# A change to a kernel

A Trainium2 kernel in Tile for eight cores. Each change is traced through the code before it is run; then its result is given, and at the end why.

## The inputs

From the reference program:

~~~python
kernel_name = 'mk_adaln_ffn_d1_seqx_r4_637a3e'
_drawn_inputs = setup_float32
def setup_float32(seed: int=0):
    np.random.seed(seed)
    _w = jnp.asarray
    def _rec_inputs():
        import jax
        import jax.numpy as jnp
        _rk = jax.random.key(0)
        x = -0.000125 + 0.9999 * jax.random.normal(jax.random.fold_in(_rk, 1), (32, 64, 256), jnp.float32)
        _lenS = 64 - jax.random.randint(jax.random.fold_in(_rk, 7), (32,), 0, max(1, 64 // 4) + 1, jnp.int32)
        _lenS2 = 64 - jax.random.randint(jax.random.fold_in(_rk, 8), (32,), 0, max(1, 64 // 4) + 1, jnp.int32)
        cond_1024 = jax.random.uniform(jax.random.fold_in(_rk, 11), (32, 256), jnp.float32, 0.0, 0.999927)
        return (x, cond_1024)
    x, cond_1024 = _rec_inputs()
    def _L0_cond_setup():
        import jax, jax.numpy as jnp
        import numpy as np
        DT = 0.001
        key = jax.random.key(0)
        k1, k2 = jax.random.split(key)
        inputs = jax.random.normal(k1, (16, 512, 256), dtype=jnp.float32)
        initial_state = jax.random.uniform(k2, (16, 256), dtype=jnp.float32)
        return {'inputs': inputs, 'initial_state': initial_state}
    _L0_cond_all = _L0_cond_setup()
    _L0_cond_in = {k: v for k, v in _L0_cond_all.items() if k in ()}
    del _L0_cond_all
    def _L0_ffn_setup():
        import jax, jax.numpy as jnp
        import numpy as np
        HID, FFN, E, K = (256, 1024, 8, 2)
        CAP_FACTOR = 1.25
        key = jax.random.key(0)
        k1, k2, k3, k4 = jax.random.split(key, 4)
        B, T = (4, 512)
        x = jax.random.normal(k1, (B, T, HID), dtype=jnp.float32)
        router_w = jax.random.normal(k2, (E, HID), dtype=jnp.float32) * 0.02
        w1 = jax.random.normal(k3, (E, HID, FFN), dtype=jnp.float32) * 0.02
        w2 = jax.random.normal(k4, (E, FFN, HID), dtype=jnp.float32) * 0.02
        return {'x': x, 'router_w': router_w, 'w1': w1, 'w2': w2}
    _L0_ffn_all = _L0_ffn_setup()
    _L0_ffn_in = {k: v for k, v in _L0_ffn_all.items() if k in ('router_w', 'w1', 'w2')}
    del _L0_ffn_all
    return {'x': x, 'cond_1024': cond_1024, 'L0_ffn_router_w': _L0_ffn_in['router_w'], 'L0_ffn_w1': _L0_ffn_in['w1'], 'L0_ffn_w2': _L0_ffn_in['w2']}
def setup_float32(seed=0):
    import zlib
    import numpy as np
    out = dict(_drawn_inputs(seed))
    spreads = {}
    factors = {}
    for name, (base, spread) in spreads.items():
        noise = np.random.default_rng([zlib.crc32(name.encode()), seed]).standard_normal(out[name].shape)
        drawn = base * np.exp(spread * noise) if base else spread * noise
        out[name] = jnp.asarray(drawn.astype(out[name].dtype))
    for name, factor in factors.items():
        out[name] = (out[name] * factor).astype(out[name].dtype)
    return out
def setup_inputs():
    return {k: jnp.asarray(v).astype(jnp.bfloat16) for k, v in setup_float32(0).items()}
~~~

## The kernel

This version passes the check below.

~~~python
import numpy as np
import ml_dtypes
import concourse.bass as bass
from concourse import mybir
from concourse.kernels.custom_comms import mesh
BF = mybir.dt.bfloat16
F32 = mybir.dt.float32
I32 = mybir.dt.int32
I8 = mybir.dt.int8
U32 = mybir.dt.uint32
ALU = mybir.AluOpType
ACT = mybir.ActivationFunctionType
AX = mybir.AxisListType
R = 8
J = 16
H = 256
F = 1024
CAP = 640
BIG = 2.0**100
EARLY = 64
OFF = 256
FIX = float(2**24)
RATE = float(np.float32(0.001)) * FIX
G = [list(range(R))]
def input_shard_spec():
    eight = ("core_a", "core_b", "hbm")
    return {
        "x": (eight, None, None),
        "cond_1024": (eight, None),
        "L0_ffn_w1": (eight, None, None),
        "L0_ffn_w2": (eight, None, None),
    }
def _bf(a):
    return np.ascontiguousarray(a.astype(ml_dtypes.bfloat16))
def _tables():
    p = np.arange(128)
    ident = np.eye(128)
    upper = p[:, None] <= p[None, :]
    iota_e = np.tile(np.arange(8), (128, 2))
    iota_j = np.tile(np.arange(1, J + 1) - OFF, (128, 8))
    mine = p[:, None] // J == np.arange(8)[None, :]
    before = p[None, :8] < p[:, None] // J
    token = np.stack([p + 1, p + 129], 1)
    tokens = np.tile(np.arange(1, 257), (128, 1))
    return _bf(np.concatenate([upper - OFF * ident, upper, iota_e, iota_j, mine, before, token, tokens], 1))
def kernel(tc, ins, outs):
    nc = tc.nc
    x, cond, rw = ins["x"], ins["cond_1024"], ins["L0_ffn_router_w"]
    w1, w2 = ins["L0_ffn_w1"], ins["L0_ffn_w2"]
    out = outs[0]
    ov = out.rearrange("(s g b) t h -> (b t) s g h", s=R, g=2)
    V, A, P, T, S = nc.vector, nc.scalar, nc.gpsimd, nc.tensor, nc.sync
    tables = _tables()
    t1 = nc.inline_tensor(tables, name="t1")
    with tc.sbuf_pool(name="sb", bufs=1) as sb, tc.psum_pool(name="ps", bufs=8) as ps:
        def bank(shape, dtype, name):
            return ps.tile(shape, dtype, name=name, tag="bank")
        xs = sb.tile([128, 2, H], BF, name="xs")
        c1 = sb.tile([128, tables.shape[1]], BF, name="c1")
        one = sb.tile([128, 128], BF, name="one")
        cr = sb.tile([128, H], BF, name="cr")
        w1s = sb.tile([128, 2, F], BF, name="w1s")
        w2s = sb.tile([128, 8, H], BF, name="w2s")
        cd = sb.tile([128, H], BF, name="cd")
        tri = sb.tile([128, 65], BF, name="tri")
        ind = sb.tile([128, 2, 65], BF, name="ind")
        ident = [sb.tile([128, 128], BF, name=f"ident{i}") for i in range(2)]
        rwt = [sb.tile([128, 2, 10], BF, name=f"rwt{i}") for i in range(2)]
        void = sb.tile([128, 10], BF, name="eight")
        toks = sb.tile([128, 9], F32, name="toks")
        A.preload_act_table(ACT.Gelu)
        V.memset(cr[:], 0.0)
        V.memset(one[:], 1.0)
        S.dma_start(out=xs[:], in_=x.rearrange("(g b) t h -> (b t) g h", b=2))
        A.dma_start(out=cd[:], in_=cond[:, :].unsqueeze(0).to_broadcast([32, 4, H]))
        S.dma_start(out=cr[0:R], in_=rw[:, :])
        A.dma_start(out=c1[:], in_=t1[:])
        third = ((0, 3), (3, 6), (6, 8))
        for a, b in third:
            S.dma_start(out=w1s[:, :, a * 128 : b * 128], in_=w1[0, :, a * 128 : b * 128].rearrange("(k p) f -> p k f", p=128))
        for a, b in third:
            S.dma_start(out=w2s[:, a:b], in_=w2[0, a * 128 : b * 128].rearrange("(k p) h -> p k h", p=128))
        V.memset(tri[:], 1.0)
        V.memset(toks[:], 0.0)
        V.memset(ind[:], 1000.0)
        for i in range(2):
            V.memset(ident[i][:], 1.0 - 2 * i)
            V.memset(rwt[i][:], (2 * i - 1) * BIG)
        V.memset(void[:, 0:8], 0.0)
        V.memset(void[:, 8:10], BIG / 256)
        def select(t, pattern, base, mult, op):
            P.affine_select(t, t, pattern, op, 0.0, base=base, channel_multiplier=mult)
        half = [slice(b * 64, b * 64 + 64) for b in range(2)]
        for b in range(2):
            select(tri[half[b]], [[1, 65]], -1, -1, ALU.is_ge)
        for b in range(2):
            select(ind[half[b]], [[-2, 2], [0, 65]], -b, 1, ALU.is_equal)
        for i in range(2):
            select(ident[i][:], [[-1, 128]], 0, 1, ALU.is_equal)
        upoff, upper = (c1[:, i * 128 : (i + 1) * 128] for i in range(2))
        ones = one[:]
        iota_e = c1[:, 256:272].rearrange("p (k e) -> p k e", k=2)
        iota_j = c1[:, 272:400].rearrange("p (e j) -> p e j", e=8)
        mine = c1[:, 400:408]
        before = c1[:, 408:416]
        token = c1[:, 416:418]
        tokens = c1[:, 418:674]
        xall = [sb.tile([128, R, H], BF, name=f"xall{g}") for g in range(2)]
        cntr = sb.tile([128, R, 2], BF, name="cntr")
        tokr = sb.tile([128, R, 9], F32, name="tokr")
        info = sb.tile([128, 3], BF, name="info")
        xr = [sb.tile([128, R, J], BF, name=f"xr{k}") for k in range(2)]
        sall = sb.tile([128, R, 256], BF, name="sall")
        pieces = ((0, 1), (1, 1), (2, 1), (3, 2), (5, 2), (7, 1))
        yall = [sb.tile([128, n, H], BF, name=f"yall{s}") for s, n in pieces]
        ysrc = [yall[i][:, s, :] for i, (s0, n) in enumerate(pieces) for s in range(n)]
        o = sb.tile([128, R, 2, H], BF, name="o")
        def expert(xr, early, gates):
            ht = sb.tile([128, 8, 128], BF, name="ht")
            groups = ((0, 2), (2, 2), (4, 2), (6, 1), (7, 1))
            h1 = [bank([128, fs, 128], F32, "h1") for f0, fs in groups]
            def up(i, k):
                f0, fs = groups[i]
                for f in range(fs):
                    fo = (f0 + f) * 128
                    T.matmul(h1[i][:, f, :], lhsT=w1s[:, k, fo : fo + 128], rhs=xr[k][:], start=k == 0 and f == 0, stop=k == 1 and f == fs - 1)
            for i, (f0, fs) in enumerate(groups):
                up(i, 0)
                up(i, 1)
                A.activation(ht[:, f0 : f0 + fs, :], h1[i][:], ACT.Gelu, scale=1000.0)
            early()
            gs = gates()
            ysend = sb.tile([128, H], BF, name="ysend")
            cut = (0, 96, H)
            y = [bank([128, cut[c + 1] - cut[c]], F32, "y") for c in range(2)]
            for f in range(8):
                for c in (1, 0):
                    T.matmul(y[c][:], lhsT=ht[:, f, :], rhs=w2s[:, f, cut[c] : cut[c + 1]], start=f == 0, stop=f == 7)
            A.mul(ysend[:, 0 : cut[1]], y[0][:], gs)
            V.tensor_tensor(out=ysend[:, cut[1] : H], in0=y[1][:], in1=gs.to_broadcast([128, H - cut[1]]), op=ALU.mult)
            return ysend
        def dispatch(stok, d):
            xsend = [sb.tile([128, 8, J], BF, name=f"xsend{k}") for k in range(2)]
            xt = [[bank([128, 4, J], F32, "xt") for h in range(2)] for k in range(2)]
            for g in (1, 0):
                for k in range(2):
                    for h in range(2):
                        T.matmul(xt[k][h][:], lhsT=stok[:, g, k * 128 : (k + 1) * 128], rhs=d[:, g, h * 4 : h * 4 + 4].rearrange("p e j -> p (e j)"), start=g == 1, stop=g == 0)
            for k in range(2):
                A.copy(xsend[k][:, 0:4], xt[k][0][:])
                V.tensor_copy(xsend[k][:, 4:8], xt[k][1][:])
            return xsend
        with tc.manual_schedule(engines={mybir.EngineType.PE, mybir.EngineType.DVE, mybir.EngineType.Activation}):
            with tc.collective(
                replica_groups=G, shared_outs=[xall[0][:], xall[1][:], cntr[:], tokr[:], info[:], xr[0][:], xr[1][:], *(y[:] for y in yall)], sems=3 + len(pieces)
            ) as cc:
                junk = bank([128, 128], F32, "junk")
                def warm(n):
                    for _ in range(n):
                        T.matmul(junk[:], lhsT=one[:], rhs=one[:], start=True, stop=True)
                lg = [bank([128, 10], F32, f"lg{g}") for g in range(2)]
                warm(18)
                for g in range(2):
                    T.matmul(lg[g][:], lhsT=one[:], rhs=void[:], start=True, stop=False)
                rx = sb.tile([128, 2, H], BF, name="rx")
                for g in range(2):
                    V.tensor_scalar(out=rx[:, g], in0=xs[:, g], scalar1=0.0, scalar2=None, op0=ALU.max)
                cum = [[bank([128, 2, 65], F32, f"cum{g}{b}") for b in range(2)] for g in range(2)]
                for g in range(2):
                    for k in range(2):
                        for b in range(2):
                            T.matmul(cum[g][b][:, k], lhsT=rx[half[b], g, k * 128 : (k + 1) * 128], rhs=tri[half[b]], start=k == 0, stop=False)
                for chunks in (((0, 0), (1, 1)), ((1, 0), (0, 1))):
                    for k in range(2):
                        for g, b in chunks:
                            T.matmul(cum[g][b][:, k], lhsT=cd[half[b], k * 128 : (k + 1) * 128], rhs=ind[half[b], g], start=False, stop=k == 1)
                warm(0)
                crt = bank([128, 2, R], F32, "crt")
                for k in range(2):
                    T.matmul(crt[:, k, :], lhsT=cr[:, k * 128 : (k + 1) * 128], rhs=ident[0][:, 0:R], start=True, stop=True)
                warm(5)
                st = sb.tile([128, 2, 128], BF, name="st")
                fl = sb.tile([128, 2, 2, 65], BF, name="fl")
                c24 = [sb.tile([128, 2, 2, 65], I32, name=f"c24_{g}") for g in range(2)]
                top = [c[:].bitcast(I8).rearrange("p b k (t q) -> p b k t q", q=4)[:, :, :, :, 3] for c in c24]
                for b in range(2):
                    V.tensor_scalar(out=c24[0][:, b], in0=cum[0][b][:], scalar1=RATE, scalar2=None, op0=ALU.mult)
                for b in (1, 0):
                    A.mul(c24[1][:, b], cum[1][b][:], RATE)
                for i in range(2):
                    A.mul(rwt[i][:, :, 0:8], crt[:], 1.0 - 2 * i)
                P.tensor_copy(fl[:, 1], top[1][:, 1])
                A.copy(fl[:, 0], top[1][:, 0])
                for b in range(2):
                    V.tensor_tensor(out=st[:, :, half[b]], in0=top[0][:, b, :, 1:65], in1=top[0][:, b, :, 0:64], op=ALU.subtract)
                cc.remote_dma_broadcast_einops(xall[0][0:EARLY], xs[0:EARLY, 0, :], remote_sem=cc.sems[2], repeat="R p c -> S p R c")
                stok = sb.tile([128, 2, H], BF, name="stok")
                stp = [bank([128, 2, 128], BF if g == 0 else F32, f"stp{g}") for g in range(2)]
                for i in range(2):
                    for k in range(2):
                        T.matmul(lg[1][half[1]], lhsT=fl[:, 1, k, 1 - i : 65 - i], rhs=rwt[i][:, k], start=False, stop=i == k == 1)
                for k in range(2):
                    T.matmul(lg[0][half[0]], lhsT=st[:, k, half[0]], rhs=rwt[0][:, k], start=False, stop=k == 1)
                for i in range(2):
                    for k in range(2):
                        T.matmul(lg[1][half[0]], lhsT=fl[:, 0, k, 1 - i : 65 - i], rhs=rwt[i][:, k], start=False, stop=i == k == 1)
                for k in range(2):
                    T.matmul(lg[0][half[1]], lhsT=st[:, k, half[1]], rhs=rwt[0][:, k], start=False, stop=k == 1)
                for k in range(2):
                    for i in range(2):
                        for b in (1, 0):
                            T.matmul(stp[1][half[b], k], lhsT=fl[:, b, k, 1 - i : 65 - i], rhs=ident[i][:], start=i == 0, stop=i == 1)
                for k in range(2):
                    T.transpose(stp[0][:, k, :], st[:, k, :], ident[0][:])
                warm(2)
                mx = sb.tile([128, 2, 8], F32, name="mx")
                mi = sb.tile([128, 2, 8], U32, name="mi")
                oh = [sb.tile([128, 16], BF, name=f"oh{g}") for g in range(2)]
                oha = [sb.tile([128, 16], BF, name=f"oha{g}") for g in range(2)]
                dm = sb.tile([128, 2, 1], F32, name="dm")
                th = sb.tile([128, 2, 1], F32, name="th")
                gate = sb.tile([128, 2, 2], F32, name="gate")
                og = sb.tile([128, 2, 16], BF, name="og")
                def onehot(out, index):
                    V.tensor_tensor(out=out[:].rearrange("p (k e) -> p k e", k=2), in0=iota_e, in1=index.unsqueeze(2).to_broadcast([128, 2, 8]), op=ALU.is_equal)
                for g in (1, 0):
                    V.max(mx[:, g, :], lg[g][:])
                for g in (1, 0):
                    V.max_index(mi[:, g, :], mx[:, g, :], lg[g][:])
                for g in (1, 0):
                    onehot(oha[g], mi[:, g, 0:2])
                P.tensor_tensor(out=dm[:], in0=mx[:, :, 0:1], in1=mx[:, :, 1:2], op=ALU.subtract)
                for g in (1, 0):
                    A.copy(stok[:, g], stp[g][:].rearrange("p k h -> p (k h)"))
                A.activation(th[:], dm[:], ACT.Tanh, scale=500.0)
                pos = [bank([128, 8], F32, f"pos{g}") for g in range(2)]
                d = sb.tile([128, 2, 8, J], BF, name="d")
                for g in (1, 0):
                    todo = [(ones, 1, k) for k in range(2) if g == 0] + [(upoff, g, k) for k in range(2)]
                    for i, (m, gg, k) in enumerate(todo):
                        T.matmul(pos[g][:], lhsT=m, rhs=oha[gg][:, k * 8 : k * 8 + 8], start=i == 0, stop=i == len(todo) - 1)
                warm(4)
                for g in (1, 0):
                    V.tensor_tensor(out=d[:, g], in0=iota_j, in1=pos[g][:].unsqueeze(2).to_broadcast([128, 8, J]), op=ALU.is_equal)
                ml = sb.tile([128, 2, 2], U32, name="ml")
                V.tensor_scalar(out=ml[:], in0=mi[:, :, 0:2], scalar1=7, scalar2=None, op0=ALU.bitwise_and)
                for g in range(2):
                    onehot(oh[g], ml[:, g])
                P.tensor_scalar(out=gate[:, :, 0:1], in0=th[:], scalar1=0.5, scalar2=0.5, op0=ALU.mult, op1=ALU.add)
                P.tensor_scalar(out=gate[:, :, 1:2], in0=th[:], scalar1=-0.5, scalar2=0.5, op0=ALU.mult, op1=ALU.add)
                for g in range(2):
                    P.tensor_tensor(
                        out=og[:, g].rearrange("p (k e) -> p k e", k=2), in0=oh[g][:].rearrange("p (k e) -> p k e", k=2), in1=gate[:, g].unsqueeze(2).to_broadcast([128, 2, 8]), op=ALU.mult
                    )
                xsend = dispatch(stok, d)
                for k in range(2):
                    cc.remote_dma_broadcast_einops(xr[k][:], xsend[k][:], remote_sem=cc.sems[(0, 8)[k]], rearrange="R p S j -> S p R j")
                ti = bank([128, 1], F32, "ti")
                for g in range(2):
                    T.matmul(ti[:], lhsT=d[:, g].rearrange("p e j -> p (e j)"), rhs=token[:, g : g + 1], start=g == 0, stop=g == 1)
                pp = bank([128, 2, 16], F32, "pp")
                T.matmul(pp[:, 0, :], lhsT=upper, rhs=oh[0][:], start=True, stop=True)
                T.matmul(pp[:, 1, :], lhsT=ones, rhs=oh[0][:], start=True, stop=False)
                T.matmul(pp[:, 1, :], lhsT=upper, rhs=oh[1][:], start=False, stop=True)
                cnt = bank([128, 24], F32, "cnt")
                for g in range(2):
                    T.matmul(cnt[:, 0:16], lhsT=ones, rhs=oh[g][:], start=g == 0, stop=g == 1)
                for i in range(4):
                    T.matmul(cnt[0:1, 16:24], lhsT=ones[:, 0:1], rhs=oha[i // 2][:, i % 2 * 8 : i % 2 * 8 + 8], start=i == 0, stop=i == 3)
                A.copy(toks[:, 0:1], ti[:])
                cnts = sb.tile([128, 16], BF, name="cnts")
                V.tensor_copy(cnts[:].rearrange("p (e k) -> p e k", k=2), cnt[:, 0:16].rearrange("p (k e) -> p e k", k=2))
                V.tensor_scalar(out=toks[0:1, 1:9], in0=cnt[0:1, 16:24], scalar1=float(J), scalar2=None, op0=ALU.is_gt)
                cc.remote_dma_broadcast_einops(cntr[:], cnts[:].rearrange("p (e k) -> p e k", k=2), remote_sem=cc.sems[1], rearrange="R p S k -> S p R k")
                cc.remote_dma_broadcast_einops(tokr[:], toks[:], remote_sem=cc.sems[1], repeat="R p c -> S p R c")
                pk = sb.tile([128, 2, 16], BF, name="pk")
                for g in range(2):
                    V.tensor_tensor(out=pk[:, g], in0=pp[:, g], in1=oh[g][:], op=ALU.mult)
                warm(8)
                inf = bank([128, 3, 8], F32, "inf")
                parts = [[og[:, g, k * 8 : k * 8 + 8] for g in range(2) for k in range(2)]] + [[pk[:, g, k * 8 : k * 8 + 8] for g in range(2)] for k in range(2)]
                for c, part in enumerate(parts):
                    for i, p in enumerate(part):
                        T.matmul(inf[:, c, :], lhsT=d[:, i * 2 // len(part)].rearrange("p e j -> p (e j)"), rhs=p, start=i == 0, stop=i == len(part) - 1)
                infm = sb.tile([128, 3, 8], F32, name="infm")
                V.tensor_tensor(out=infm[:], in0=inf[:], in1=mine.unsqueeze(1).to_broadcast([128, 3, 8]), op=ALU.mult)
                infs = sb.tile([128, 3, 1], BF, name="infs")
                with nc.allow_low_precision("one of the eight terms is not zero"):
                    V.reduce_sum(out=infs[:], in_=infm[:], axis=AX.X)
                cc.remote_dma_broadcast_einops(xall[0][EARLY:128], xs[EARLY:128, 0, :], remote_sem=cc.sems[2], repeat="R p c -> S p R c")
                cc.remote_dma_broadcast_einops(info[:], infs[:].rearrange("p c o -> p (c o)"), remote_sem=cc.sems[2], rearrange="R (S j) c -> S (R j) c", sizes={"j": J})
                cc.remote_dma_broadcast_einops(xall[1][:], xs[:, 1, :], remote_sem=cc.sems[3], repeat="R p c -> S p R c")
                for k in range(2):
                    cc.wait_inc(cc.sems[(0, 8)[k]], 16, acquire=[xr[k][:]])
                cc.wait_inc(cc.sems[1], 32, acquire=[cntr[:], tokr[:]])
                cc.wait_inc(cc.sems[2], 48, acquire=[info[:], xall[0][:]])
                rem = sb.tile([128, 2], F32, name="rem")
                def scatter(r):
                    V.tensor_scalar(out=sall[:, r], in0=tokens, scalar1=tokr[:, r, 0:1], scalar2=None, op0=ALU.is_equal)
                def room():
                    offr = sb.tile([128, 2, R], F32, name="offr")
                    off = sb.tile([128, 2, 1], F32, name="off")
                    V.tensor_tensor(out=offr[:], in0=cntr[:].rearrange("p r k -> p k r"), in1=before.unsqueeze(1).to_broadcast([128, 2, R]), op=ALU.mult)
                    V.reduce_sum(out=off[:], in_=offr[:], axis=AX.X)
                    V.tensor_scalar(out=rem[:], in0=off[:].rearrange("p k o -> p (k o)"), scalar1=-1.0, scalar2=float(CAP), op0=ALU.mult, op1=ALU.add)
                    V.tensor_scalar(out=rem[:], in0=rem[:], scalar1=0.0, scalar2=None, op0=ALU.max)
                    scatter(0)
                def gates():
                    fit = sb.tile([128, 2], F32, name="fit")
                    V.tensor_tensor(out=fit[:], in0=info[:, 1:3], in1=rem[:], op=ALU.is_le)
                    gs = sb.tile([128, 1], F32, name="gs")
                    V.scalar_tensor_tensor(out=gs[:], in0=fit[:, 0:1], scalar=fit[:, 1:2], in1=info[:, 0:1], op0=ALU.mult, op1=ALU.mult)
                    scatter(1)
                    return gs[:]
                flag = sb.tile([1, 1], I32, name="flag")
                ysend = expert(xr, room, gates)
                for r in range(2, R):
                    scatter(r)
                for i, (s0, n) in enumerate(pieces):
                    cc.remote_dma_broadcast_einops(
                        yall[i][:], ysend[s0 * J : (s0 + n) * J, :], remote_sem=cc.sems[min(3 + i, 7)], repeat="R (s j) h -> S (R j) s h", sizes={"j": J}
                    )
                cc.wait_inc(cc.sems[3], 32, acquire=[yall[0][:], xall[1][:]])
                for i in (1, 2, 3):
                    cc.wait_inc(cc.sems[3 + i], 16, acquire=[yall[i][:]])
                cc.wait_inc(cc.sems[7], 32, acquire=[yall[4][:], yall[5][:]])
            po = [[bank([128, n, H], F32, "po") for g in range(2)] for s0, n in pieces]
            def residual(i):
                s0, n = pieces[i]
                T.matmul(po[i][0][:], lhsT=ident[0][:], rhs=xall[0][:, s0 : s0 + n], start=True, stop=False)
            for i in range(4):
                residual(i)
            for i, (s0, n) in enumerate(pieces):
                for g in (1, 0):
                    for s in range(s0, s0 + n):
                        T.matmul(po[i][g][:, s - s0], lhsT=sall[:, s, g * 128 : (g + 1) * 128], rhs=ysrc[s], start=g == 1, stop=g == 1 or s == s0 + n - 1)
                if i in (3, 4):
                    residual(i + 1)
                V.tensor_tensor(out=o[:, s0 : s0 + n, 1], in0=po[i][1][:], in1=xall[1][:, s0 : s0 + n], op=ALU.add)
                if i == 4:
                    with nc.allow_low_precision("a sum of up to 64 ones, in an integer"):
                        V.reduce_sum(out=flag[:], in_=tokr[0:1, :, 1:9], axis=AX.XY)
                A.copy(o[:, s0 : s0 + n, 0], po[i][0][:])
                S.dma_start(out=ov[:, s0 : s0 + n], in_=o[:, s0 : s0 + n])
            full = nc.values_load(flag[0:1, 0:1], min_val=0, max_val=64)
        with tc.If(full > 0):
            stall = sb.tile([128, R, 2, 2, 128], BF, name="stall")
            stmine = sb.tile([128, 2, 2, 128], BF, name="stmine")
            V.tensor_copy(stmine[:, 0], st[:])
            for b in range(2):
                V.tensor_tensor(out=stmine[:, 1, :, half[b]], in0=fl[:, b, :, 1:65], in1=fl[:, b, :, 0:64], op=ALU.subtract)
            mesh.tile_mesh_allgather_device(
                tc,
                stall[:].rearrange("p r g k t -> p r (g k t)"),
                stmine[:].rearrange("p g k t -> p (g k t)"),
                "R p f -> S p R f",
                replica_groups=G,
            )
            facts = sb.tile([128, 8, 2, 3], BF, name="facts")
            for g in range(2):
                V.tensor_tensor(out=facts[:, :, g, 0], in0=og[:, g, 0:8], in1=og[:, g, 8:16], op=ALU.add)
                for k in range(2):
                    V.tensor_copy(facts[:, :, g, 1 + k], pk[:, g, k * 8 : k * 8 + 8])
            factr = sb.tile([128, R, 2, 3], BF, name="factr")
            mesh.tile_mesh_alltoall_device(
                tc, factr[:].rearrange("p r g c -> p r (g c)"), facts[:].rearrange("p e g c -> p e (g c)"), replica_groups=G
            )
            run = sb.tile([128, R, 2], F32, name="run")
            V.memset(run[:, 0], float(CAP))
            for r in range(1, R):
                V.tensor_tensor(out=run[:, r], in0=run[:, r - 1], in1=cntr[:, r - 1], op=ALU.subtract)
            V.tensor_scalar(out=run[:], in0=run[:], scalar1=0.0, scalar2=None, op0=ALU.max)
            ga = sb.tile([128, R, 2], F32, name="ga")
            ok = sb.tile([128, R, 2, 2], F32, name="ok")
            V.tensor_tensor(out=ok[:], in0=factr[:, :, :, 1:3], in1=run[:].unsqueeze(2).to_broadcast([128, R, 2, 2]), op=ALU.is_le)
            V.tensor_tensor(out=ga[:], in0=ok[:, :, :, 0], in1=ok[:, :, :, 1], op=ALU.mult)
            V.tensor_tensor(out=ga[:], in0=ga[:], in1=factr[:, :, :, 0], op=ALU.mult)
            part = sb.tile([128, R, 2, H], BF, name="part")
            with tc.For_i(0, R, 2) as r0:
                hq = sb.tile([128, 8, 2, 2, 128], BF, name="hq")
                for f in range(8):
                    hp = bank([128, 2, 2, 128], F32, "hp")
                    for k in range(2):
                        T.matmul(hp[:], lhsT=w1s[:, k, f * 128 : f * 128 + 128], rhs=stall[:, bass.ds(r0, 2), :, k], start=k == 0, stop=k == 1)
                    A.activation(hq[:, f], hp[:], ACT.Gelu, scale=1000.0)
                for r in range(2):
                    for g in range(2):
                        yp = bank([128, H], F32, "yp")
                        for f in range(8):
                            T.matmul(yp[:], lhsT=hq[:, f, r, g], rhs=w2s[:, f], start=f == 0, stop=f == 7)
                        V.tensor_tensor(
                            out=part[:, bass.ds(r0 + r, 1), g], in0=yp[:].unsqueeze(1), in1=ga[:, bass.ds(r0 + r, 1), g : g + 1].to_broadcast([128, 1, H]), op=ALU.mult
                        )
            parts = sb.tile([128, R, 2, H], BF, name="parts")
            mesh.tile_mesh_alltoall_device(
                tc, parts[:].rearrange("p r g h -> p r (g h)"), part[:].rearrange("p r g h -> p r (g h)"), replica_groups=G
            )
            total = sb.tile([128, 2, H], F32, name="total")
            V.reduce_sum(out=total[:], in_=parts[:].rearrange("p r g h -> p g h r"), axis=AX.X)
            osend = sb.tile([128, 2, H], BF, name="osend")
            V.tensor_tensor(out=osend[:], in0=total[:], in1=xs[:], op=ALU.add)
            oall = sb.tile([128, R, 2, H], BF, name="oall")
            mesh.tile_mesh_allgather_device(
                tc, oall[:].rearrange("p r g h -> p r (g h)"), osend[:].rearrange("p g h -> p (g h)"), "R p f -> S p R f", replica_groups=G
            )
            S.dma_start(out=ov, in_=oall[:])
~~~

## The check

Each version is built for the chip and then run in the instruction-level simulator with its race detector on. The run must end, and the outputs must be finite and agree with the reference within bounds. A version can fail by a data race, a semaphore race, a deadlock, NaN or inf, wrong values, a read of memory that it has not written, or a refusal by the build. The simulator fills memory that was never written with NaN and refuses most reads of bytes that still belong to an earlier tile. Tile gives a tile its slot at its first write; tiles of one tag take their slots in the order in which the code first writes them, while other ready work may be reordered; a deadlock over slots is found when the kernel is built.

## Change 1, to the kernel above

~~~diff
--- before.py
+++ after.py
@@ -142,10 +142,10 @@
         def dispatch(stok, d):
             xsend = [sb.tile([128, 8, J], BF, name=f"xsend{k}") for k in range(2)]
             xt = [[bank([128, 4, J], F32, "xt") for h in range(2)] for k in range(2)]
-            for g in (1, 0):
+            for g in range(2):
                 for k in range(2):
                     for h in range(2):
-                        T.matmul(xt[k][h][:], lhsT=stok[:, g, k * 128 : (k + 1) * 128], rhs=d[:, g, h * 4 : h * 4 + 4].rearrange("p e j -> p (e j)"), start=g == 1, stop=g == 0)
+                        T.matmul(xt[k][h][:], lhsT=stok[:, g, k * 128 : (k + 1) * 128], rhs=d[:, g, h * 4 : h * 4 + 4].rearrange("p e j -> p (e j)"), start=g == 0, stop=g == 1)
             for k in range(2):
                 A.copy(xsend[k][:, 0:4], xt[k][0][:])
                 V.tensor_copy(xsend[k][:, 4:8], xt[k][1][:])
@@ -170,7 +170,7 @@
                     for k in range(2):
                         for b in range(2):
                             T.matmul(cum[g][b][:, k], lhsT=rx[half[b], g, k * 128 : (k + 1) * 128], rhs=tri[half[b]], start=k == 0, stop=False)
-                for chunks in (((0, 0), (1, 1)), ((1, 0), (0, 1))):
+                for chunks in (((0, 0), (0, 1)), ((1, 0), (1, 1))):
                     for k in range(2):
                         for g, b in chunks:
                             T.matmul(cum[g][b][:, k], lhsT=cd[half[b], k * 128 : (k + 1) * 128], rhs=ind[half[b], g], start=False, stop=k == 1)
@@ -183,36 +183,32 @@
                 fl = sb.tile([128, 2, 2, 65], BF, name="fl")
                 c24 = [sb.tile([128, 2, 2, 65], I32, name=f"c24_{g}") for g in range(2)]
                 top = [c[:].bitcast(I8).rearrange("p b k (t q) -> p b k t q", q=4)[:, :, :, :, 3] for c in c24]
-                for b in range(2):
-                    V.tensor_scalar(out=c24[0][:, b], in0=cum[0][b][:], scalar1=RATE, scalar2=None, op0=ALU.mult)
-                for b in (1, 0):
-                    A.mul(c24[1][:, b], cum[1][b][:], RATE)
-                for i in range(2):
-                    A.mul(rwt[i][:, :, 0:8], crt[:], 1.0 - 2 * i)
+                V.tensor_scalar(out=c24[0][:, 0], in0=cum[0][0][:], scalar1=RATE, scalar2=None, op0=ALU.mult)
+                for g, b in ((0, 1), (1, 1), (1, 0)):
+                    A.mul(c24[g][:, b], cum[g][b][:], RATE)
+                A.copy(rwt[0][:, :, 0:8], crt[:])
                 P.tensor_copy(fl[:, 1], top[1][:, 1])
                 A.copy(fl[:, 0], top[1][:, 0])
                 for b in range(2):
                     V.tensor_tensor(out=st[:, :, half[b]], in0=top[0][:, b, :, 1:65], in1=top[0][:, b, :, 0:64], op=ALU.subtract)
+                V.tensor_scalar(out=rwt[1][:, :, 0:8], in0=crt[:], scalar1=-1.0, scalar2=None, op0=ALU.mult)
                 cc.remote_dma_broadcast_einops(xall[0][0:EARLY], xs[0:EARLY, 0, :], remote_sem=cc.sems[2], repeat="R p c -> S p R c")
                 stok = sb.tile([128, 2, H], BF, name="stok")
                 stp = [bank([128, 2, 128], BF if g == 0 else F32, f"stp{g}") for g in range(2)]
+                for b in range(2):
+                    for k in range(2):
+                        T.matmul(lg[0][half[b]], lhsT=st[:, k, half[b]], rhs=rwt[0][:, k], start=False, stop=k == 1)
                 for i in range(2):
                     for k in range(2):
-                        T.matmul(lg[1][half[1]], lhsT=fl[:, 1, k, 1 - i : 65 - i], rhs=rwt[i][:, k], start=False, stop=i == k == 1)
-                for k in range(2):
-                    T.matmul(lg[0][half[0]], lhsT=st[:, k, half[0]], rhs=rwt[0][:, k], start=False, stop=k == 1)
-                for i in range(2):
-                    for k in range(2):
-                        T.matmul(lg[1][half[0]], lhsT=fl[:, 0, k, 1 - i : 65 - i], rhs=rwt[i][:, k], start=False, stop=i == k == 1)
-                for k in range(2):
-                    T.matmul(lg[0][half[1]], lhsT=st[:, k, half[1]], rhs=rwt[0][:, k], start=False, stop=k == 1)
-                for k in range(2):
+                        for b in (1, 0):
+                            T.matmul(lg[1][half[b]], lhsT=fl[:, b, k, 1 - i : 65 - i], rhs=rwt[i][:, k], start=False, stop=i == k == 1)
+                for k in range(2):
+                    T.transpose(stp[0][:, k, :], st[:, k, :], ident[0][:])
+                def floors(k):
                     for i in range(2):
                         for b in (1, 0):
                             T.matmul(stp[1][half[b], k], lhsT=fl[:, b, k, 1 - i : 65 - i], rhs=ident[i][:], start=i == 0, stop=i == 1)
-                for k in range(2):
-                    T.transpose(stp[0][:, k, :], st[:, k, :], ident[0][:])
-                warm(2)
+                floors(0)
                 mx = sb.tile([128, 2, 8], F32, name="mx")
                 mi = sb.tile([128, 2, 8], U32, name="mi")
                 oh = [sb.tile([128, 16], BF, name=f"oh{g}") for g in range(2)]
@@ -223,24 +219,27 @@
                 og = sb.tile([128, 2, 16], BF, name="og")
                 def onehot(out, index):
                     V.tensor_tensor(out=out[:].rearrange("p (k e) -> p k e", k=2), in0=iota_e, in1=index.unsqueeze(2).to_broadcast([128, 2, 8]), op=ALU.is_equal)
-                for g in (1, 0):
-                    V.max(mx[:, g, :], lg[g][:])
-                for g in (1, 0):
-                    V.max_index(mi[:, g, :], mx[:, g, :], lg[g][:])
-                for g in (1, 0):
-                    onehot(oha[g], mi[:, g, 0:2])
+                V.max(mx[:, 0, :], lg[0][:])
+                V.max_index(mi[:, 0, :], mx[:, 0, :], lg[0][:])
+                V.max(mx[:, 1, :], lg[1][:])
+                onehot(oha[0], mi[:, 0, 0:2])
+                V.max_index(mi[:, 1, :], mx[:, 1, :], lg[1][:])
+                onehot(oha[1], mi[:, 1, 0:2])
                 P.tensor_tensor(out=dm[:], in0=mx[:, :, 0:1], in1=mx[:, :, 1:2], op=ALU.subtract)
-                for g in (1, 0):
-                    A.copy(stok[:, g], stp[g][:].rearrange("p k h -> p (k h)"))
+                A.copy(stok[:, 0], stp[0][:].rearrange("p k h -> p (k h)"))
                 A.activation(th[:], dm[:], ACT.Tanh, scale=500.0)
                 pos = [bank([128, 8], F32, f"pos{g}") for g in range(2)]
                 d = sb.tile([128, 2, 8, J], BF, name="d")
-                for g in (1, 0):
-                    todo = [(ones, 1, k) for k in range(2) if g == 0] + [(upoff, g, k) for k in range(2)]
-                    for i, (m, gg, k) in enumerate(todo):
-                        T.matmul(pos[g][:], lhsT=m, rhs=oha[gg][:, k * 8 : k * 8 + 8], start=i == 0, stop=i == len(todo) - 1)
+                for k in range(2):
+                    T.matmul(pos[0][:], lhsT=upoff, rhs=oha[0][:, k * 8 : k * 8 + 8], start=k == 0, stop=k == 1)
+                for k in range(2):
+                    T.matmul(pos[1][:], lhsT=ones, rhs=oha[0][:, k * 8 : k * 8 + 8], start=k == 0, stop=False)
+                floors(1)
+                A.copy(stok[:, 1], stp[1][:].rearrange("p k h -> p (k h)"))
+                for k in range(2):
+                    T.matmul(pos[1][:], lhsT=upoff, rhs=oha[1][:, k * 8 : k * 8 + 8], start=False, stop=k == 1)
                 warm(4)
-                for g in (1, 0):
+                for g in range(2):
                     V.tensor_tensor(out=d[:, g], in0=iota_j, in1=pos[g][:].unsqueeze(2).to_broadcast([128, 8, J]), op=ALU.is_equal)
                 ml = sb.tile([128, 2, 2], U32, name="ml")
                 V.tensor_scalar(out=ml[:], in0=mi[:, :, 0:2], scalar1=7, scalar2=None, op0=ALU.bitwise_and)
~~~

### Trace

1. Inventory in diff order.
   - `dispatch`: the `for g` order becomes 0, 1, and start/stop flip to match; four "xt" banks.
   - Cond matmuls: `chunks` regrouped by g; the four `cum` banks.
   - Scaling: `c24[0][:, 1]` moves from V to A, `rwt[0]` is written by `A.copy`, and `rwt[1]` by a `V.tensor_scalar` placed after the `st` subtractions.
   - Logits: `lg[0]` comes before `lg[1]`, with halves interleaved in `lg[1]`. The `stp[0]` transposes come before `floors(0)`, and `warm(2)` is removed.
   - Routing: V.max/max_index/onehot run for g=0 first. `pos[0]` loses the `ones` term and `pos[1]` gains it from `oha[0]`. `floors(1)` and the `stok[:, 1]` copy sit between the `pos[1]` matmuls. `d` is written g=0 first.
   - No semaphore, pool or shape changes.

2. Cond matmuls. `cum[g][b]` are four separate "bank" tiles. The rx loop starts each with `start=k == 0`, which clears the bank's bits; k=1 overwrites its own cleared columns, and the cd matmuls then run with `start=False`. New order: (0,0),(0,1) for k=0, then k=1, then (1,0),(1,1). Could two row tiles write one bank? Row tile b (partitions 0-63 or 64-127) only ever writes `cum[g][b]`, so neighbours from different row tiles hit different banks. Every column is already set by an rx matmul, so each cd matmul adds. Closed.

3. Scaling, values. `A.mul(c24[g][:, b], cum[g][b][:], RATE)` for (0,1), (1,1), (1,0), plus V for (0,0), covers all four pieces once. Does a V-to-A move alter the integer? The operation is an fp32 product converted to int32, the same form ScalarE already applies to g=1 in the passing code. Products above 2^24 are already whole numbers in fp32, so conversion rounding cannot matter there; below that, only a value next to a top-byte edge could be affected. `top[0][:, b]` is then read by V after both writers, and Tile orders the A-to-V dependency. `rwt[0]` previously took crt × 1.0, now a copy; `rwt[1]` takes crt × -1.0. Columns 8:10 keep -BIG and +BIG from the memsets. Values are unchanged.

4. Scaling, banks. `crt` is now read by A and by V. The Trainium skill's PSUM page says two engines reading one bank and quadrant at once collide. Is the pair ordered? Tile serializes same-bank accesses of two engines within a tensor, and `crt` is one tile. `cum[0][0]` (V) and `cum[0][1]` (A) are different tiles, so different banks. The write of `rwt[1]` is legal: PSUM fp32 source, SBUF bf16 output on VectorE, one PSUM input.

5. Logit accumulation. `lg[g]` opens with the `one`/`void` matmul at start=True over 128 partitions and 10 columns, so all bits are set. Later matmuls use start=False. For `lg[0]`: b=0 k=0,1; b=1 k=0,1. For `lg[1]`: (i,k,b) = (0,0,1),(0,0,0),(0,1,1), …, (1,1,0). Does interleaving halves disturb a group? The halves are partitions 0-63 and 64-127, different quadrants, and no start flag clears anything. Each half still receives i=0 k=0, i=0 k=1, i=1 k=0, i=1 k=1, so even the sum order matches the old one. K is 128, hence a single row tile.

6. Writers before readers. `lg[0]` reads `st` and `rwt[0]`; `lg[1]` reads `fl` and both `rwt`. All are issued above these lines. A first reads `stp[0]`, after both transposes; `stok[:, 1]` is copied after `floors(1)`. `floors` captures `stp` and `fl`, both defined by then.

7. `stp[1]` across two calls. `floors(0)`: starts (b=1, then 0) at i=0, then i=1 adds. `floors(1)` starts again in the same bank and clears the bits for k=0 too. Is k=0 lost? Only bits are cleared, not data, and no later matmul writes k=0 without start. The old code had the same clear between k=0 and k=1. The intervening matmuls go to `pos` banks. Values hold.

8. `pos`. `pos[0]`: two upoff matmuls, start at k=0, stop at k=1. `pos[1]`: ones/`oha[0]` k=0 start, k=1; then `floors(1)` in another bank; then upoff/`oha[1]` k=0,1, stop on the last. Total is count of g=0 tokens plus inclusive rank in g=1, minus 256 where chosen. A chosen first token gives 1-256, matching `iota_j` entry 1. An unchosen one gives at least 0 and matches none of -255..-240. Slots thus run g=0 then g=1, the reverse of before. Does any consumer assume the old order? `ti`, `inf` and `xt` all go through `d`; `pk` comes from `pp`, in global token order from `oh`; the overflow flag uses counts. None does.

9. `dispatch`. g=0 start, g=1 stop, with four separate banks, so no start clears another open group. `stok[:, 0]`, `d[:, 0]` and then the g=1 halves are all written earlier.

10. Bank slots, 8. First writes: junk, lg0, lg1, four cum, crt = 8. stp0 and then stp1 need two slots, released by cum readers on V and A; those precede and depend on no later PE work. pos0 and pos1 take two more freed ones: live junk, lg0, lg1, stp0, stp1, pos0, pos1 = 7. The four xt need one free slot plus those released by max_index (lg), the stok copies (stp), or d (pos); all are issued before xt. No shortage.

11. Fixed-order cycles on PE, DVE and Activation. DVE: c24[0][:,0], st b=0, st b=1 (waits for A's first mul), rwt[1], max 0, index 0, max 1, onehot 0, index 1, onehot 1, d0, d1. A: three muls, copies, stok 0, th (needs Pool's dm, which needs both mx), stok 1. PE: pos0 waits for onehot 0; `floors(1)` waits for nothing on A past fl; upoff/`oha[1]` waits for onehot 1. Each edge points backwards in the written order, so no cycle. Dropping `warm(2)` removes only junk writes that no instruction reads.

12. Index chain on V. `V.max_index(mi[:, 0, :], mx[:, 0, :], lg[0][:])` follows its own max; `onehot(oha[0])` reads `mi[:, 0, 0:2]` after it. `ml` reads both mi halves later. Partition starts are all 0, so the quadrant hazard has no mismatched inputs.

13. Weighing. No step leaves an unordered access, a lost accumulation or a slot cycle. The riskiest new access is the `floors(1)` restart in the `stp[1]` bank while `pos[1]` is open: it is safe because the clear touches only bits of a bank whose k=0 columns are finished, and `pos[1]` has its own bank. The two-engine `crt` read is next, closed by same-bank serialization. The forecast is a pass, with residual doubt in builder behaviour.

Verdict before the run: it passes the check (chance of passing: 90 in 100).

### Result

The version passed the check.

## Why change 1 passed

A near version read memory that it had not written, or went out of bounds:

~~~text
concourse.bass_interp.WorkerFailure: Worker process crashed during simulation: 2 (exit code 1), 4 (exit code 1), 6 (exit code 1), 7 (exit code 1), 8 (exit code 1)
Worker 2 raised RuntimeError: Attempt to read data for psum tensor stp1_234 (id: 10) accessed memory that's potentially conflicting with
- cum00_189 (line 57, id: 4)
(The other workers' errors are in this exception's `raised`, and on stderr.)
~~~

From that version to this one:

~~~diff
--- before.py
+++ after.py
@@ -227,6 +227,5 @@
                 onehot(oha[1], mi[:, 1, 0:2])
                 P.tensor_tensor(out=dm[:], in0=mx[:, :, 0:1], in1=mx[:, :, 1:2], op=ALU.subtract)
-                for g in range(2):
-                    A.copy(stok[:, g], stp[g][:].rearrange("p k h -> p (k h)"))
+                A.copy(stok[:, 0], stp[0][:].rearrange("p k h -> p (k h)"))
                 A.activation(th[:], dm[:], ACT.Tanh, scale=500.0)
                 pos = [bank([128, 8], F32, f"pos{g}") for g in range(2)]
@@ -237,4 +236,5 @@
                     T.matmul(pos[1][:], lhsT=ones, rhs=oha[0][:, k * 8 : k * 8 + 8], start=k == 0, stop=False)
                 floors(1)
+                A.copy(stok[:, 1], stp[1][:].rearrange("p k h -> p (k h)"))
                 for k in range(2):
                     T.matmul(pos[1][:], lhsT=upoff, rhs=oha[1][:, k * 8 : k * 8 + 8], start=False, stop=k == 1)
~~~

The change splits the `stp[1]` build in two: `floors(0)` writes columns `[half[b], 0]` for both halves, and `floors(1)` writes `[half[b], 1]` only after the `ones` matmuls into `pos[1]`. `A.copy(stok[:, 1], stp[1][:]...)` reads both column blocks at once, so it must be written after both calls. In this version it stands directly after `floors(1)`, so every byte has a writer that precedes the read.

In the near version the loop `for g in range(2): A.copy(stok[:, g], ...)` stood before `floors(1)`. The copy then came first in the code and could not depend on the later matmuls. The message shows the effect: reading `stp1_234` touched memory "potentially conflicting with" `cum00_189`, the earlier owner of those bytes under the shared tag "bank".

The sizes agree. `cum00` is 2 × 65 fp32, or 520 bytes per partition. `stp1`'s k=0 block covers only 512 of them, and its missing k=1 block spans bytes 512 to 1023. So 8 bytes of the old tile are likely the overlap. The deciding rule, that most reads of bytes still belonging to an earlier tile are refused, this copy's among them, comes from the stated check and the message. On a chip the near copy would likely take stale values into `stok`; not run.

The trace in hindsight. The forecast was right. Step 6 decided it: "`stok[:, 1]` is copied after `floors(1)`", with `stp[0]` read after both transposes. It did not work out that the copy spans both k blocks, nor what an earlier copy would read. Step 13 instead ranked the `floors(1)` bit clear as riskiest. Step 7 closes that correctly: the clear leaves the data alone, and the k=0 columns get no later matmul without a start.

Step 3 leaned on VectorE and ScalarE giving equivalent int32 conversions, which the printed lines do not prove. The result settles it only within the check's bounds. It also bears out the slot count of step 10, as far as no deadlock over slots, and settles the builder doubt of step 13 for this build.

To carry over. When a PSUM tile's writes are split into two calls and one is moved later, check that every copy of the whole tile is also written after the last call, since the slot may still hold an earlier tile's bytes.
